# A change to a kernel

A Trainium2 kernel in Tile. Each change is traced through the code before it is run; then its result is given, and at the end why.

## The inputs

From the reference program:

~~~python
kernel_name = 'mk_recurrent_d2_jaxref_r8_9585d6'
~~~

The reference program's inputs, by name, type and shape:

~~~text
L0_attn_x: float32 [4, 512, 128]
L0_attn_Wq: float32 [128, 1024]
L0_attn_Wk: float32 [128, 1024]
L0_attn_Wv: float32 [128, 1024]
L0_attn_Wo: float32 [1024, 128]
L0_attn_betas: float32 [1, 16, 1, 64]
L0_attn_memory0: float32 [1, 16, 64, 64]
L0_attn_z0: float32 [1, 16, 1, 64]
L0_ffn_Wr: float32 [128, 8]
L0_ffn_Wg: float32 [8, 128, 64]
L0_ffn_Wu: float32 [8, 128, 64]
L0_ffn_Wd: float32 [8, 64, 128]
L0_ffn_Sg: float32 [128, 128]
L0_ffn_Su: float32 [128, 128]
L0_ffn_Sd: float32 [128, 128]
L0_ffn_expert_bias: float32 [8]
L1_attn_Wq: float32 [128, 128]
L1_attn_bq: float32 [128]
L1_attn_Wk: float32 [128, 128]
L1_attn_bk: float32 [128]
L1_attn_Wv: float32 [128, 128]
L1_attn_bv: float32 [128]
L1_attn_Wo: float32 [128, 128]
L1_attn_bo: float32 [128]
L1_attn_phase_modulators: float32 [16, 16]
L1_attn_interference_weights: float32 [16]
L1_ffn_wg1: float32 [128, 32]
L1_ffn_bg1: float32 [32]
L1_ffn_wg2: float32 [32, 8]
L1_ffn_w_in: float32 [8, 128, 256]
L1_ffn_w_out: float32 [8, 256, 128]
~~~

## The kernel

This version passes the check below. Parts that the changes do not touch are left out, as marked.

~~~python
import math
from contextlib import ExitStack
from types import SimpleNamespace
import numpy as np
import concourse.bass as bass
import concourse.tile as tile
from concourse import bass_isa, mybir
from concourse.masks import make_identity
from concourse._compat import with_exitstack
F32 = mybir.dt.float32
I32 = mybir.dt.int32
BF16 = mybir.dt.bfloat16
U32 = mybir.dt.uint32
AF = mybir.ActivationFunctionType
ALU = mybir.AluOpType
AX = mybir.AxisListType
PSUM = bass.MemoryType.PSUM
P = 128
B, S, D = 4, 512, 128
NT = 16
EPS = 1e-5
H0, DK, LSEG = 16, 64, 64
NEG = -1e30
SUM_MIN, SUM_MAX = 1e-25, 1e30
# ... lines 25 to 30 stand in the diff
SCALE1 = 1.0 / math.sqrt(D1)
COS_IS_ONE = 2.0**-13
A = 0.48
LIMIT = 0.6
NF = 2
POLY = 6
STRIP = 32
VALUES = 18
HALF = 64
# ... lines 40 to 50 left out
def channel_weights():
    s = LIMIT * np.cos((np.arange(161) + 0.5) * np.pi / 161)
    a = (1 - np.cos((np.arange(81) + 0.5) * np.pi / 81)) / 2
    parts = [np.ones_like(s), *(np.exp(f * A * s) for f in (1, 2)), s * s * s, s * s, s]
    c = np.linalg.lstsq(np.stack(parts, 1), np.exp(np.outer(s, a)), rcond=1e-15)[0]
    return np.polynomial.chebyshev.chebfit(2 * a - 1, c.T, POLY).T
def bc(ap, axis, n):
    shape = list(ap.shape)
    return ap.unsqueeze(axis).to_broadcast(shape[:axis] + [n] + shape[axis:])
class Kernel:
    def __init__(self, ctx, tc, ins, out):
        self.ctx, self.tc, self.nc, self.i, self.out = ctx, tc, tc.nc, ins, out
# ... lines 63 to 65 left out
    def load_first(self, pool, pool_attn, crossed=False):
# ... lines 67 to 70 left out
        self.wr = pool.tile([P, NE], F32, name="wr")
        nc.gpsimd.dma_start(out=self.wr, in_=i["L0_ffn_Wr"])
        self.ebias = pool.tile([P, NE], F32, name="ebias")
# ... lines 74 to 78 left out
        self.sd = pool.tile([P, D], F32, name="sd")
        nc.gpsimd.dma_start(out=self.sd, in_=i["L0_ffn_Sd"])
        self.wg = pool.tile([P, NE, F0], F32, name="wg")
        nc.sync.dma_start(out=self.wg, in_=i["L0_ffn_Wg"].rearrange("e d f -> d e f"))
        self.wu = pool.tile([P, NE, F0], F32, name="wu")
        nc.sync.dma_start(out=self.wu, in_=i["L0_ffn_Wu"].rearrange("e d f -> d e f"))
        self.wd = pool.tile([P, NE // 2, D], F32, name="wd")
# ... lines 86 to 89 left out
        for w in ("Wq", "Wk", "Wv"):
            t = pool_attn.tile([P, H0 * DK], F32, name=f"l0{w}")
            nc.sync.dma_start(out=t, in_=i[f"L0_attn_{w}"])
            self.wqkv.append(t)
        self.wo = pool_attn.tile([P, H0, D], F32, name="l0wo")
# ... lines 95 to 99 left out
        be = i["L0_attn_betas"][0, :, 0].rearrange("(hp a p) v -> a p hp v", a=2, p=2)
        self.gate = pool_attn.tile([P, 4, 2, DK], F32, name="gate")
        for p in range(2):
            for a in range(2):
                for x in range(2):
                    rows, cols = (a, slice(x, 4, 2))
                    if crossed:
                        rows, cols = (a + x) % 2, slice(2 * a, 2 * a + 2)
# ... lines 108 to 111 left out
    def load_memory(self, pool):
# ... lines 113 to 118 left out
        for p in range(2):
# ... lines 120 to 123 left out
            nc.gpsimd.affine_select(
                out=self.cap[half], in_=self.cap[half], pattern=[[1, LSEG]],
                compare_op=ALU.is_ge, fill=NEG, base=0, channel_multiplier=-1,
            )
    def load_memory_any(self, pool):
# ... lines 129 to 137 left out
        self.mask = pool.tile([P, LSEG], F32, name="mask")
        nc.gpsimd.memset(self.mask, 0.0)
        for p in range(2):
            half = self.mask[p * 64 : p * 64 + 64, :]
            nc.gpsimd.affine_select(
                out=half, in_=half, pattern=[[-1, LSEG]], compare_op=ALU.is_ge,
                fill=NEG, base=0, channel_multiplier=1,
# ... lines 145 to 165 left out
    def load_second(self, pool, aside):
        nc, i = self.nc, self.i
        self.w1, self.b1, self.wt, self.bt = {}, {}, {}, {}
        for w in ("q", "k", "v"):
            own = aside.tile([P, D], F32, name=f"l1w{w}")
# ... lines 171 to 180 left out
            if w != "v":
                self.b1[w] = pool.tile([P, 1], F32, name=f"l1b{w}")
                own = i[f"L1_attn_b{w}"].rearrange("(r m d o) -> m r d o", m=4, r=4, o=1)
# ... lines 184 to 194 left out
        for q in range(4):
            for o in range(2):
                rows = slice(o * 64 + q * WL, o * 64 + (q + 1) * WL)
# ... lines 198 to 214 left out
    def load_experts(self, pool):
# ... lines 216 to 222 left out
        self.w_in = pool.tile([P, NE, HF], F32, name="w_in")
        nc.sync.dma_start(out=self.w_in, in_=i["L1_ffn_w_in"].rearrange("e d h -> d e h"))
        self.w_out = pool.tile([P, NE, 2, D], F32, name="w_out")
# ... lines 226 to 238 left out
    def of_batch(self, what, layer, b):
        return self.top.tile([P, 4, P], F32, name=f"{what}{layer}_{b}", tag=f"{what}{b}")
    def normed(self, pool, mv, rstd, layer, n):
        xn = pool.tile([P, D], F32, name=f"xn{layer}_{n}", tag="xn", bufs=4)
        self.vec1(self.nc.vector.tensor_scalar(
            xn, self.x[:, n, :], mv[:, n, 0:1], rstd[:, n : n + 1], ALU.subtract, ALU.mult
        ))
        return xn
    def pin(self, ins):
        return self.tc.keep_in_program_order(ins)
    def mm1(self, *args, **kw):
        return self.pin(self.nc.tensor.matmul(*args, **kw))
    def act1(self, *args, **kw):
        return self.pin(self.nc.scalar.activation(*args, **kw))
    def vec1(self, ins):
        return self.pin(ins)
    def pool1(self, ins):
        return self.pin(ins)
    def dma1(self, out, in_):
        return self.pin(self.nc.sync.dma_start(out=out, in_=in_))
# ... lines 259 to 262 left out
        for at in range(0, 96, 32):
# ... lines 264 to 278 left out
    def norm_ffn0(self, layer, aside=None):
        nc, tc = self.nc, self.tc
        v = nc.vector
        xnT, g0 = ([self.of_batch(w, layer, b) for b in range(B)] for w in ("xnT", "g"))
        with tc.tile_pool(name=f"f0_{layer}", bufs=1) as pool, tc.tile_pool(
            name=f"f0p_{layer}", bufs=1, space=PSUM
        ) as psum:
# ... lines 286 to 300 left out
            def tiles(b):
                return slice(b * 4, b * 4 + 4)
            def name(what, *at):
                return "_".join(map(str, (what, layer) + at))
            def sums(b):
                self.norm_sums(pool, mv, layer, range(b * 4, b * 4 + 4))
            def normed(b):
                xn[b] = [self.normed(pool, mv, rstd, layer, b * 4 + k) for k in range(4)]
# ... lines 309 to 349 left out
                idf = pool.tile([P, 4, 2], F32, name=name("idf", b), tag="idf", bufs=2)
                self.vec1(v.tensor_copy(idf, idx[:, tiles(b), 0:2]))
                at = pool.tile([P, 4, 2, NE], F32, name=name("at", b), tag="at", bufs=2)
# ... lines 353 to 373 left out
                part[b] = pool.tile([96, 4, P], BF16, name=name("part", b), tag="part", bufs=2)
                self.act1(part[b], pt[:96], AF.Copy)
            def down(b, j, h, w):
                if j < 0:
                    eo[b] = psum.tile([P, 4, D], F32, name=name("eo", b), tag="eo", bufs=2)
                for k in range(4):
                    self.mm1(
                        eo[b][:, k, :], lhsT=h[:, k, :], rhs=w,
                        start=(j < 0 and k == 0), stop=(j == NE // 2 - 1 and k == 3),
                    )
                if j == NE // 2 - 1:
                    self.act1(g0[b], eo[b], AF.Silu)
# ... lines 386 to 441 left out
    def attn0(self, xnT, g0, stack, psum, between):
        nc, tc = self.nc, self.tc
        halves = [slice(0, 64), slice(64, 128)]
        self.sums0 = self.late.tile([P, 2, 2, 4], F32, name="sums0")
# ... lines 446 to 461 left out
        def narrow(name):
            return psum.tile([P, S], F32, name=name, tag="t", bufs=2)
# ... lines 464 to 527 left out
        def elu_exp(n, w):
            t = pool.tile([P, 8, 64], F32, name=f"elu{w}{n}", tag=f"elu{w}")
            up = pool.tile([P, 8, 64], F32, name=f"up{w}{n}", tag="up")
# ... lines 531 to 533 left out
        def elu(n, w):
            t, up = seg[n][w]
# ... lines 536 to 576 left out
        def update(n):
            old = self.mz[(n % 8 + 1) % 2 + 1 if n % 8 else 0]
            new = self.mz[n % 2 + 1]
            sk, v = seg[n]["sk"], vone[n % 4]
            ps = wide(f"mu{n}").rearrange("p a (hp c) -> p a hp c", hp=4)[:, :, :, 0 : DK + 1]
            for hp in range(4):
                for a in range(2):
                    for p in range(2):
                        self.mm1(
                            ps[halves[p], a, hp], lhsT=sk[halves[a], hp, p], rhs=v[halves[a], hp, p],
                            start=True, stop=True,
                        )
            self.vec1(nc.vector.tensor_tensor(new, old, ps.rearrange("d a hp v -> d hp a v"), ALU.add))
        def attend(n):
# ... lines 591 to 602 left out
            both = pool.tile([P, 2, 2, 4], F32, name=f"rd{n}", tag="rd")
            sums = both[:, 0]
# ... lines 605 to 611 left out
        def attended(n):
# ... lines 613 to 621 left out
            dst = attT[n // 4][:, :, n % 4].rearrange("p c (u y t) -> p c u y t", u=2, y=4)
# ... lines 623 to 625 left out
        def output(h):
            ps = wide(f"po{h}")
            for c in range(16):
                for p in range(2):
                    self.mm1(
                        ps[:, p, 0:D], lhsT=attT[h][halves[p], c].rearrange("v s x -> v (s x)"),
# ... lines 632 to 636 left out
            sg = pool.tile([P, 2, D], F32, name=f"sg{h}", tag="sg")
            self.vec1(nc.vector.tensor_tensor(sg, ps[:, :, 0:D], gate, ALU.mult))
            nc.gpsimd.tensor_add(self.x[:, two, :], self.x[:, two, :], sg)
        nseg = 8 * B
# ... lines 641 to 659 left out
        for n in range(nseg):
# ... lines 661 to 677 left out
            if not last(n):
                update(n)
            for f, *args in between.get(n - 0.5, []):
# ... lines 681 to 690 left out
            if ahead:
                elu(n + 2, 1)
            for chunk in chunks[1:]:
                chunk()
            if n % 4 == 2 and n > 4:
                output(n // 4 - 1)
            if not nxt:
                attended(n - 1)
# ... lines 699 to 705 stand in the diff
        top = pool.tile([P, NT, 8], F32, name=f"top{layer}")
# ... lines 707 to 712 stand in the diff
            return "_".join(map(str, (what, layer) + at))
        def narrow(what, *at):
            return psum.tile([P, 4, P], F32, name=name(what, *at), tag="t", bufs=2)
        def sums(b):
            self.norm_sums(pool, mv, layer, range(b * 4, b * 4 + 4))
# ... lines 718 to 724 stand in the diff
                self.pin(nc.tensor.transpose(pt[:, k, :], xn[b][k], self.ident))
            xnT[b] = self.of_batch("xnT", layer, b)
            self.act1(xnT[b], pt, AF.Copy)
        def hidden(b):
            pg = narrow("pgr", b)
            self.mm1(pg[:G1], lhsT=self.wg1, rhs=xnT[b], start=True, stop=True)
            hid[b] = pool.tile([G1, 4, P], F32, name=name("gT", b), tag="gT", bufs=2)
            self.act1(hid[b], pg[:G1], AF.Gelu, bias=self.bg1)
        def logits(b):
            lp = narrow("lp", b)[:, :, 0:NE]
            for k in range(4):
                self.mm1(lp[:, k, :], lhsT=hid[b][:, k, :], rhs=self.wg2, start=True, stop=True)
            sm = pool.tile([P, 4], F32, name=name("sm", b), tag="sm", bufs=2)
            self.vec1(v.tensor_reduce(sm, lp, AX.X, ALU.max, negate=True))
            pb = pool.tile([P, 4, NE], F32, name=name("pb", b), tag="pb", bufs=2)
            self.vec1(v.tensor_tensor(pb, lp, bc(sm, 2, NE), ALU.add))
            self.act1(pb, pb, AF.Exp)
            hid[b] = sm, pb
        def chosen(b):
            sm, pb = hid[b]
            self.vec1(v.tensor_reduce(sm, pb, AX.X, ALU.add))
            self.vec1(v.reciprocal(sm, sm))
            self.vec1(v.tensor_mul(pb, pb, bc(sm, 2, NE)))
            for k in range(4):
                n = b * 4 + k
                self.vec1(v.max(top[:, n, :], pb[:, k, :]))
                self.vec1(v.max_index(idx[:, n, :], top[:, n, :], pb[:, k, :]))
            idf = pool.tile([P, 4, 2], F32, name=name("idf", b), tag="idf", bufs=2)
            self.vec1(v.tensor_copy(idf, idx[:, tiles(b), 0:2]))
            at = pool.tile([P, 4, 2, NE], F32, name=name("at", b), tag="at", bufs=2)
# ... lines 755 to 760 stand in the diff
            ps = psum.tile([P, 2, S], F32, name=name("ph", b, e), tag="w", bufs=3)
            for c in range(2):
                self.mm1(
                    ps[:, c], lhsT=self.w_in[:, e, c * P : (c + 1) * P], rhs=xnT[b],
                    start=True, stop=True,
                )
            out[b, e] = pool.tile([P, 2, 4, P], F32, name=name("h", b, e), tag="h", bufs=3)
            self.act1(out[b, e].rearrange("p c k t -> p c (k t)"), ps, AF.Gelu)
        def down(b, e):
            h, eo = out[b, e], narrow("eo", b, e)
            if e == 0:
                acc[b] = self.of_batch("g", layer, b)
            for k in range(4):
                for c in range(2):
                    self.mm1(
                        eo[:, k, :], lhsT=h[:, c, k, :], rhs=self.w_out[:, e, c, :],
                        start=(c == 0), stop=(c == 1),
                    )
            for k in range(4):
                w = gw[:, b * 4 + k, e : e + 1]
                if e == 0:
                    self.vec1(v.tensor_scalar_mul(acc[b][:, k, :], eo[:, k, :], w))
                else:
# ... lines 784 to 804 stand in the diff
        self.pool1(self.nc.gpsimd.tensor_scalar(t, t, 0.5, 0.5, ALU.mult, ALU.add))
        self.pool1(self.nc.gpsimd.tensor_mul(acc, acc, t))
    def cos_turns(self, out, turns, tmp):
        nc = self.nc
        nc.vector.tensor_scalar(tmp, turns, 0.25, MAGIC, ALU.add, ALU.add)
        nc.vector.scalar_tensor_tensor(tmp, tmp, MAGIC, turns, ALU.subtract, ALU.subtract)
        nc.scalar.activation(out, tmp, AF.Sin, bias=self.half_pi[: out.shape[0]], scale=-TWO_PI)
    def scales1(self, pool, keep):
# ... lines 813 to 818 left out
        nc.vector.scalar_tensor_tensor(
            self.scl.rearrange("p h w -> p w h"), self.pm, SCALE1, self.pm, ALU.mult, ALU.mult
        )
        nc.vector.tensor_scalar_mul(self.iw, self.iw, 1.0 / WL)
    def heads1(self, pool, keep):
        nc = self.nc
        of = {}
        for each in (32, WL):
            m = pool.tile([P, 4], F32, name=f"of{each}")
            nc.gpsimd.memset(m, 1.0)
            for at in range(0, P, each * 4):
                part = m[at : at + each * 4]
                nc.gpsimd.affine_select(
                    out=part, in_=part, pattern=[[-each, 4]], compare_op=ALU.is_ge, fill=0.0,
                    base=0, channel_multiplier=1,
                )
                nc.gpsimd.affine_select(
                    out=part, in_=part, pattern=[[each, 4]], compare_op=ALU.is_ge, fill=0.0,
                    base=each - 1, channel_multiplier=-1,
                )
            of[each] = m
        place = self.ident
        for n in (64, 32, 16, 8):
            sum_ = pool.tile([P, n], F32, name=f"place{n}")
            nc.gpsimd.tensor_add(sum_, place[:, 0:n], place[:, n : 2 * n])
            place = sum_
        one, n3 = place[:, 0:1], SCALE1**3
# ... lines 846 to 848 left out
        )):
            nc.gpsimd.tensor_scalar(self.count[:, k : k + 1], one, a, c, ALU.mult, ALU.add)
        big = pool.tile([P, 1], F32, name="bigs")
        nc.gpsimd.tensor_scalar(big, one, BIG, None, ALU.mult)
        nc.gpsimd.tensor_add(self.count[:, 3:4], self.count[:, 3:4], big)
        return of
    def mixing1(self, pool, keep, psum):
# ... lines 856 to 860 left out
        of = self.heads1(pool, keep)
# ... lines 862 to 865 left out
        for j in range(6):
            for k in range(n):
                nc.gpsimd.memset(cw[:, j, k : k + 1], float(w[j, k]))
        row = pool.tile([n, 1], F32, name="row")
        col = pool.tile([P, n], F32, name="col")
        for t, pattern, step in ((row, [[0, 1]], 1), (col, [[1, n]], 0)):
            nc.gpsimd.iota(
                t, pattern=pattern, base=0, channel_multiplier=step,
                allow_small_or_imprecise_dtypes=True,
            )
        own = pool.tile([n, 2, 4, 32], F32, name="own")
        nc.gpsimd.memset(own, 0.0)
        yield
        rows = pool.tile([n, WL, H1], F32, name="rows")
# ... lines 880 to 907 left out
        ps = psum.tile([P, 2, WL * H1], F32, name="ownp", tag="t")
# ... lines 909 to 936 left out
        self.act1(self.gate, self.gate, AF.Tanh, scale=0.5)
    def begin1(self):
# ... lines 939 to 944 left out
        for k in range(2):
            strip = keep.tile([P, VALUES + 4 * H1 * STRIP], F32, name=f"strip{k}")
            nc.gpsimd.memset(strip, 0.0)
            own = strip[:, VALUES:].rearrange("p (k h c) -> p k h c", k=4, h=H1)
# ... lines 949 to 951 left out
            self.sets1.append((strip, own, lin, keep.tile([P, 4], F32, name=f"ones{k}")))
        self.first1, self.second1 = (
            [keep.tile([P, 4, S], F32, name=f"{w}{mm}") for mm in range(2)]
            for w in ("first", "second")
        )
        self.third1 = keep.tile([P, 4, S], F32, name="third")
        self.now1, self.banks1, self.inv1, self.prod1 = {}, {}, {}, {}
    def prepare1(self, b, xnT, psum, tag):
        nc, pool, toks = self.nc, self.a1q, xnT[b]
        strip, own, lin, ones = self.sets1[b % 2]
        norms = self.bounds[:, 0 : 2 * B * H1].rearrange("p (a b h) -> p a b h", a=2, b=B)
        now = self.now1.setdefault(b, {})
        now.update(strip=strip, lin=lin, ones=ones)
        feat = self.feat.rearrange("p h k (j d) -> p (h k) j d", d=D1)
        def spare(what):
            return pool.tile([P, S], F32, name=f"{what}{b}", tag="left", bufs=2)
# ... lines 968 to 973 left out
        def tokens(w):
# ... lines 975 to 987 left out
            def rest(ps):
# ... lines 989 to 1046 left out
                dram = now["parts" + w] = self.a1d.tile(
                    [P, 2, 4, S], BF16, name=f"{w}d{b}", tag=f"{w}d"
                )
# ... lines 1050 to 1171 left out
        at = VALUES + (k * H1 + h) * STRIP - 9 * slot
# ... lines 1173 to 1179 left out
        src, row, full = now["table"], 4 * S, 8 * S
# ... lines 1181 to 1202 left out
        quads, first, third = (
            t[:, two] for t in (self.second1[mm], self.first1[mm], self.third1)
        )
# ... lines 1206 to 1211 left out
    def bank1(self, b, mm):
        now, psum = self.now1[b], self.a1p
        def pe():
# ... lines 1215 to 1218 left out
            for x, src in enumerate((self.second1[mm], self.first1[mm], self.third1)):
                for r in range(4):
                    for o in range(2):
                        rows = slice(o * HALF, (o + 1) * HALF)
# ... lines 1223 to 1233 left out
    def sums1(self, b, mm):
        psum = self.a1p
# ... lines 1236 to 1246 left out
        def rest(ps):
# ... lines 1248 to 1253 left out
    def quotients1(self, b, mm, x):
        psum = self.a1p
        def pe():
            out = []
            for o in range(2):
                ps = psum.tile([P, S], F32, name=f"mix{b}_{mm}_{x}_{o}", tag="mix", bufs=2)
                rows = slice(o * 64, o * 64 + 64)
# ... lines 1261 to 1266 left out
        def rest(out):
# ... lines 1268 to 1278 left out
    def output1(self, b, g1):
        nc, psum = self.nc, self.a1p
# ... lines 1281 to 1289 left out
        def rest(po):
            y = self.a1.tile([P, 4, D], F32, name=f"y{b}", tag="pr1", bufs=2)
# ... lines 1292 to 1323 left out
    def end1(self, b, g1):
        nc, pool, psum = self.nc, self.a1, self.a1p
# ... lines 1326 to 1336 left out
        def begun(k):
# ... lines 1338 to 1342 left out
        def sums(half):
# ... lines 1344 to 1353 left out
        def mix(k):
# ... lines 1355 to 1359 left out
            for x in range(2):
                for o in range(2):
                    rows = slice(o * 64, o * 64 + 64)
                    self.mm1(
                        ps[o][:, x], lhsT=self.to_mix[rows, x, 1].rearrange("p q r -> p (q r)"),
                        rhs=inv[rows, k], start=True, stop=True,
# ... lines 1366 to 1371 left out
        def output(k):
            po, t = out[k // 2][:, k % 2, 0:D], prods[k]
            for x in range(2):
                for o in range(2):
                    self.mm1(
# ... lines 1377 to 1379 left out
            r = pool.tile([P, D], F32, name=f"re{k}", tag="re", bufs=1)
            self.vec1(v.tensor_mul(r, po, g1[b][:, k]))
            self.vec1(v.tensor_add(y[:, k], r, y[:, k]))
            self.dma1(self.tiles_of(self.out, b * 4 + k), y[:, k])
        for k in range(4):
            begun(k)
        for f, k in (
            (sums, 0), (inverse, 0), (sums, 1), (inverse, 1), (mix, 0), (inverse, 2), (mix, 1),
# ... lines 1388 to 1390 left out
    def scores1(self, i, psum, tag, bufs):
# ... lines 1392 to 1397 left out
        for r in range(4):
            rows = slice(r % 2 * HALF, r % 2 * HALF + HALF)
            self.mm1(
                out[r // 2][:, r % 2], lhsT=now["k", m][rows, r // 2, k * P : (k + 1) * P],
                rhs=now["q", m][rows, r // 2], start=True, stop=True,
            )
        return out
    def function1(self, i, f, src, place=None):
        out = []
        for pair in range(2):
            if place is not None:
                t = place[:, 2 * pair : 2 * pair + 2]
            else:
                t = self.a1.tile([P, 2, S], F32, name=f"e{f}_{i}_{pair}", tag=f"e{f}", bufs=4)
            if f == 0:
                self.act1(t, src[pair], AF.Exp, scale=SCALE1 * A)
            elif i and pair and i % 16 in RELIEVED[i // 16 == B - 1]:
                self.vec1(self.nc.vector.tensor_mul(t, src[pair], src[pair]))
            else:
                self.act1(t, src[pair], AF.Square)
            out.append(t)
        return out
    def opening1(self, psum, tag, bufs):
        for m in range(3):
# ... lines 1422 to 1428 stand in the diff
            name="a1p", bufs=1, space=PSUM
        ) as self.a1p:
            pool, psum = self.a1, self.a1p
            def scores(i):
                return self.scores1(i, psum, "s", 2)
            function = self.function1
            accs = {}
            def over_keys(i, f, ex):
                b, m, k = i // 16, i // 4 % 4, i % 4
                if k == 0 and f == 0:
                    accs[b, m] = psum.tile([P, S], F32, name=f"acc{b}_{m}", tag="acc", bufs=2)
                for r in range(4):
                    self.mm1(
# ... lines 1442 to 1446 left out
            def bank0(b, m):
                t = pool.tile([P, S], F32, name=f"bank0_{b}_{m}", tag="bank0", bufs=3)
                self.vec1(nc.vector.tensor_scalar(
                    t, accs.pop((b, m)), self.now1[b]["ones"][:, m : m + 1], None, ALU.add
                ))
                self.banks1[b, m, 0] = t
            def mixing(b, t):
                if t in (1, 5, 6, 11) and b == 0:
                    return None
                den, first, second, last = (9, 12, 13, 14) if b == B - 1 else (10, 13, 14, 15)
                return {
                    1: lambda: self.sums1(b - 1, 1), 5: lambda: self.quotients1(b - 1, 1, 0),
                    6: lambda: self.quotients1(b - 1, 1, 1), 11: lambda: self.output1(b - 1, g1),
# ... lines 1460 to 1463 left out
            def evicted(waiting):
                return [(rest, evict[0](ps) if evict else ps) for ps, rest, *evict in waiting]
            n = B * 16
# ... lines 1467 to 1469 left out
            def put(table, at, *what):
                table.setdefault(at, []).append(what)
            for fb in range(B):
                at = fb * 16
                for mm, load, two, other, three, four in (
                    (0, -5, (-1, 0), 1, (0, 2), (4, 6)) if fb else (0, 0, (1, 2), 1, (3, 4), (6, 7)),
                    (1, 1, (7, 9), 9, (9, 10), (11, 12 if fb == B - 1 else 13)),
                ):
                    for what in ("first", "second"):
                        put(loads, at + load, fb, mm, what)
                    put(loads, at + other, fb, mm, "third")
                    for half in range(2):
                        put(quads, at + two[half], fb, mm, half)
                        put(cubes, at + three[half], fb, mm, 0, half)
                        put(cubes, at + four[half], fb, mm, 1, half)
            waiting, late = [], []
# ... lines 1486 to 1491 stand in the diff
                    m = t // 4 + (3 if i == 2 else 2)
                    if i != 6 and b + m // 4 < B:
                        self.operands1(b + m // 4, m % 4)
                for which in loads.get(i, []):
                    self.loaded1(*which)
                nxt = i + 1 < n
                for f, e in enumerate((first, second)):
# ... lines 1499 to 1504 left out
                chunks = [mixing(b, t)] + [
                    x for fb, at in ((b + 1, t), (b + 2, t - 16)) if fb < B
                    for x in self.prepared1(fb, xnT, psum, ("mix", 2)).get(at, [])
                ]
                waiting = [(pe(), *more) for pe, *more in filter(None, chunks)]
                for f in late:
                    f()
                if b == B - 1 and t in (3, 11):
                    large[t // 8]()
                late = [f for f in [rest(x) for rest, x in ready] if f]
# ... lines 1515 to 1523 left out
            bank0(B - 1, 3)
            self.end1(B - 1, g1)
        return flag
    def attn0_any(self, xnT, g0):
        nc, tc = self.nc, self.tc
        with tc.tile_pool(name="a0c", bufs=2) as pool, tc.tile_pool(
            name="a0cp", bufs=2, space=PSUM
        ) as psum:
            nc.scalar.activation(self.gate, self.gate, AF.Sigmoid)
            vone = []
            for k in range(3):
                t = pool.tile([P, 4, 2, DK + 1], F32, name=f"vone{k}", bufs=1)
                nc.gpsimd.memset(t[:, :, :, DK : DK + 1], 1.0)
                vone.append(t)
            n_seg = 0
            for b in range(B):
                mz = self.mz0
                for g in range(2):
                    qT, kT, vT, sqT = self.project0_any(pool, psum, xnT, b, g)
# ... lines 1543 to 1550 left out
                    for p in range(2):
                        n, half = b * 4 + g * 2 + p, slice(p * 64, p * 64 + 64)
                        po = psum.tile([P, D], F32, name=f"po{n}", tag="proj")
# ... lines 1554 to 1561 left out
    def project0_any(self, pool, psum, xnT, b, g):
        nc = self.nc
        outs = []
        for wi, w in enumerate(self.wqkv):
            dst = pool.tile([P, 32, 64], F32, name=f"pj{b}_{g}_{wi}", tag=f"pj{wi}")
# ... lines 1567 to 1604 left out
        nc.vector.tensor_reduce(nmx, pr, AX.X, ALU.max, negate=True)
# ... lines 1606 to 1684 left out
    def project1_any(self, xnT, keep):
        nc, tc = self.nc, self.tc
        self.qk = {}
        with tc.tile_pool(name="p1", bufs=1) as pool, tc.tile_pool(
# ... lines 1689 to 1715 left out
    def attn1_any(self, g1):
        nc, tc = self.nc, self.tc
        tag = "c"
        with tc.tile_pool(name=f"a1{tag}", bufs=2) as pool, tc.tile_pool(
# ... lines 1720 to 1738 left out
    def head1(self, pool, psum, name, n, b, h, comb):
        nc = self.nc
        u, rows = h // 4, slice((h % 4) * 32, (h % 4) * 32 + D1)
        ps = psum.tile([P, S], F32, name=f"s{name}", tag="s")
        nc.tensor.matmul(
            ps, lhsT=self.qk["q"][rows, u, n, :],
            rhs=self.qk["k"][rows, u, b * 4 : b * 4 + 4, :], start=True, stop=True,
        )
        acc = pool.tile([P, S], F32, name=f"acc{name}", tag="acc")
        for w0 in range(0, WL, WC):
            part = f"{name}_{w0}"
            ex = pool.tile([P, WC, S], F32, name=f"ex{part}", tag="ex", bufs=3)
            den = pool.tile([P, WC], F32, name=f"den{part}", tag="den")
            scl = self.scl[:, h, w0 : w0 + WC]
            nc.vector.tensor_tensor(ex, bc(ps, 1, WC), bc(scl, 2, S), ALU.mult)
            tu = pool.tile([P, WC, S], F32, name=f"tu{part}", tag="tu", bufs=1)
            tm = pool.tile([P, WC, S], F32, name=f"tm{part}", tag="tm", bufs=1)
            nc.scalar.activation(
                tu, ex, AF.Square, scale=math.sqrt(KERR / (2.0 * math.pi))
# ... lines 1758 to 1760 left out
            nmx = pool.tile([P, WC], F32, name=f"nmx{part}", tag="nmxc")
            nc.vector.tensor_reduce(nmx, ex, AX.X, ALU.max, negate=True)
# ... lines 1763 to 1769 left out
            for w in range(WC):
                if w0 + w == 0:
                    nc.vector.tensor_scalar_mul(acc, ex[:, w, :], den[:, w : w + 1])
                else:
                    nc.vector.scalar_tensor_tensor(
                        acc, ex[:, w, :], den[:, w : w + 1], acc, ALU.mult, ALU.add
                    )
        pt = psum.tile([P, 4, P], F32, name=f"pt{name}", tag="pt")
        for k in range(4):
            nc.tensor.transpose(pt[:, k, :], acc[:, k * P : (k + 1) * P], self.ident)
# ... lines 1780 to 1789 left out
    def run(self):
        nc, tc, ctx = self.nc, self.tc, self.ctx
        self.top = ctx.enter_context(tc.tile_pool(name="top", bufs=1))
        self.eps = self.top.tile([P, 1], F32, name="eps")
        nc.vector.memset(self.eps, EPS)
        self.half_pi = self.top.tile([P, 1], F32, name="half_pi")
        nc.vector.memset(self.half_pi, math.pi / 2.0)
        self.ident = self.top.tile([P, P], F32, name="ident")
        make_identity(nc, self.ident)
        self.iota = self.top.tile([P, NE], F32, name="iota")
        nc.gpsimd.iota(
            self.iota, pattern=[[1, NE]], base=0, channel_multiplier=0,
            allow_small_or_imprecise_dtypes=True,
        )
        self.x = self.top.tile([P, NT, D], F32, name="x")
        late = self.late = ctx.enter_context(tc.tile_pool(name="late", bufs=1))
        with tc.tile_pool(name="wf1", bufs=1) as wf1, tc.tile_pool(name="f1", bufs=1) as f1:
            stack = ExitStack()
            w0 = stack.enter_context(tc.tile_pool(name="w0", bufs=1))
            with tc.tile_pool(name="wf0", bufs=1) as wf0:
                self.load_first(wf0, w0, True)
                xnT, g0 = self.norm_ffn0(0, lambda pool, psum: self.mixing1(pool, late, psum))
# ... lines 1812 to 1818 stand in the diff
                    21: [(first.turned, 0), (first.normed, 1)],
                    22: [(first.turned, 1), (first.hidden, 0), (first.hidden, 1)],
                    23: [(first.logits, 0), (first.logits, 1), (first.chosen, 0)],
                    30.5: [(first.up, 0, 0)],
                })
                second, prep = ExitStack(), []
                def begin():
                    stack.close()
                    keep, a1q, dram = (
                        tc.tile_pool(name="a1k", bufs=1, side="right"),
                        tc.tile_pool(name="a1q", bufs=1, side="right"),
                        tc.tile_pool(name="a1d", bufs=2, space=bass.MemoryType.DRAM),
                    )
                    self.keep1, self.a1q, self.a1d = map(second.enter_context, (keep, a1q, dram))
                    self.begin1()
                    steps = self.prepare1(0, first.xnT, psum, ("t", 2))
                    for at, each in steps.items():
                        prep.extend(each if at == 0 else [each] if each else [])
                    ahead = self.prepare1(1, first.xnT, psum, ("t", 2))
                    prep.extend([ahead[-7]])
                def prepare():
                    each = prep.pop(0)
                    for pe, rest, *evict in each if isinstance(each, list) else [each]:
                        ps = pe()
                        after = rest(evict[0](ps) if evict else ps)
# ... lines 1844 to 1861 stand in the diff
            self.run_any()
    def run_any(self):
        tc = self.tc
        with tc.tile_pool(name="wf1c", bufs=1) as wf1:
            self.load_experts(wf1)
            with tc.tile_pool(name="w0c", bufs=1) as w0:
                self.load_first(w0, w0)
                self.load_memory_any(w0)
                xnT, g0 = self.norm_ffn0(2)
                self.attn0_any(xnT, g0)
            with tc.tile_pool(name="f1c", bufs=1) as pool, tc.tile_pool(
                name="f1cp", bufs=1, space=PSUM
            ) as psum:
                first = self.begin_ffn1(pool, psum, 3)
                for b in range(B):
                    first.sums(b)
                first.scale(0, B)
                for b in range(B):
                    for f in ("normed", "turned", "hidden", "logits", "chosen"):
                        getattr(first, f)(b)
                self.ffn1(first, {})
                for b in range(B):
                    self.gate1(pool, first.acc[b], f"c{b}")
        with tc.tile_pool(name="keep", bufs=1) as keep:
            with tc.tile_pool(name="l2c", bufs=1) as pool:
                self.scales1(pool, keep)
                self.load_second_any(pool, keep)
                self.project1_any(first.xnT, keep)
            self.attn1_any(first.acc)
@with_exitstack
def kernel_body(ctx: ExitStack, tc: tile.TileContext, ins: dict, out: bass.AP):
    Kernel(ctx, tc, ins, out).run()
_OUTS = [((4, 512, 128), "float32")]
def kernel(**inputs):
# ... lines 1896 to 1900 left out
    for name in inputs:
        a = _np.ascontiguousarray(inputs[name])
        arrays[f"in_{name}_dram"] = a
        args[name] = nc.dram_tensor(
# ... lines 1905 to 1914 left out
~~~

## The check

Each version is built for the chip and then run in the instruction-level simulator with its race detector on. The run must end, and the outputs must be finite and agree with the reference within bounds. A version can fail by a data race, a semaphore race, a deadlock, NaN or inf, wrong values, a read of memory that it has not written, or a refusal by the build. The simulator fills memory that was never written with NaN and refuses most reads of bytes that still belong to an earlier tile. Tile gives a tile its slot at its first write; tiles of one tag take their slots in the order in which the code first writes them, while other ready work may be reordered; a deadlock over slots is found when the kernel is built.

## Change 1, to the kernel above

~~~diff
--- before.py
+++ after.py
@@ -25,6 +25,7 @@
 CUT = 600.0
 NE, F0 = 8, 64
 HF, G1 = 256, 32
+ROOM = 64
 H1, D1, WL = 16, 8, 16
 WC = 8
 KERR = 2.7e-18 * 1000000.0
@@ -699,7 +700,7 @@
             for f, *args in between.get(n, []):
                 f(*args)
         return [lambda: attended(nseg - 1), lambda: output(2 * B - 1)]
-    def begin_ffn1(self, pool, psum, layer):
+    def begin_ffn1(self, pool, psum, layer, rooms=False):
         nc, v = self.nc, self.nc.vector
         mv = pool.tile([P, NT, 2], F32, name=f"mv{layer}")
         rstd = pool.tile([P, NT], F32, name=f"rstd{layer}")
@@ -707,6 +708,28 @@
         idx = pool.tile([P, NT, 8], U32, name=f"idx{layer}")
         gw = pool.tile([P, NT, NE], F32, name=f"gw{layer}")
         xnT, acc, xn, hid, out = {}, {}, {}, {}, {}
+        parts, picked, place, ids, rows, sent, got = {}, {}, {}, {}, {}, {}, {}
+        if rooms:
+            ones = pool.tile([P, P], F32, name="ones1", tag="xr", bufs=1)
+            nc.gpsimd.memset(ones, 1.0)
+            nc.gpsimd.affine_select(
+                out=ones, in_=ones, pattern=[[1, P]], compare_op=ALU.is_ge, fill=0.0,
+                base=-1, channel_multiplier=-1,
+            )
+            before = pool.tile([P, P], BF16, name="before")
+            nc.gpsimd.tensor_copy(before, ones)
+            places = pool.tile([P, ROOM], F32, name="places")
+            nc.gpsimd.iota(
+                places, pattern=[[1, ROOM]], base=1, channel_multiplier=0,
+                allow_small_or_imprecise_dtypes=True,
+            )
+            base = pool.tile([P, 4], F32, name="base")
+            nc.gpsimd.iota(
+                base, pattern=[[ROOM, 4]], base=-1, channel_multiplier=0,
+                allow_small_or_imprecise_dtypes=True,
+            )
+        def chooses(b):
+            return rooms and b > 0
         def tiles(b):
             return slice(b * 4, b * 4 + 4)
         def name(what, *at):
@@ -718,7 +741,22 @@
         def scale(first, end):
             self.norm_scale(mv, rstd, slice(first * 4, end * 4))
         def normed(b):
-            xn[b] = [self.normed(pool, mv, rstd, layer, b * 4 + k) for k in range(4)]
+            x4 = pool.tile([P, 4, D], F32, name=name("xn", b), tag="xn", bufs=1)
+            for k in range(4):
+                n = b * 4 + k
+                self.vec1(v.tensor_scalar(
+                    x4[:, k], self.x[:, n, :], mv[:, n, 0:1], rstd[:, n : n + 1],
+                    ALU.subtract, ALU.mult,
+                ))
+            xn[b] = [x4[:, k] for k in range(4)]
+            if not chooses(b):
+                return
+            part = parts[b] = pool.tile([P, 3, 4, D], BF16, name=name("xp", b), tag="xp", bufs=2)
+            rest = pool.tile([P, 4, D], F32, name=name("xr", b), tag="xr", bufs=1)
+            self.act1(part[:, 0], x4, AF.Copy)
+            self.pool1(nc.gpsimd.tensor_sub(rest, x4, part[:, 0]))
+            self.act1(part[:, 1], rest, AF.Copy)
+            self.pool1(nc.gpsimd.tensor_sub(part[:, 2], rest, part[:, 1]))
         def turned(b):
             pt = narrow("lnt", b)
             for k in range(4):
@@ -755,6 +793,13 @@
             self.vec1(v.tensor_tensor(
                 at, bc(bc(self.iota, 1, 2), 1, 4), bc(idf, 3, NE), ALU.is_equal
             ))
+            if chooses(b):
+                mask = pool.tile([P, 4, NE], BF16, name=name("mask", b), tag="mask", bufs=2)
+                self.vec1(v.tensor_add(mask, at[:, :, 0], at[:, :, 1]))
+                gates = self.late.tile([P, 4, 2], F32, name=name("gates", b))
+                self.vec1(v.tensor_copy(gates, top[:, tiles(b), 0:2]))
+                picked[b] = at, idf, mask, gates
+                return
             self.vec1(v.tensor_mul(at, at, bc(top[:, tiles(b), 0:2], 3, NE)))
             self.vec1(v.tensor_add(gw[:, tiles(b), :], at[:, :, 0], at[:, :, 1]))
         def up(b, e):
@@ -784,21 +829,97 @@
                     self.vec1(v.scalar_tensor_tensor(
                         acc[b][:, k, :], eo[:, k, :], w, acc[b][:, k, :], ALU.mult, ALU.add
                     ))
+        def placed(b):
+            at, idf, mask, _ = picked[b]
+            ps = psum.tile([P, 4, NE], F32, name=name("pn", b), tag="t", bufs=2)
+            self.mm1(ps, lhsT=before, rhs=mask, start=True, stop=True)
+            t = place[b] = pool.tile([P, 4, NE], F32, name=name("place", b), tag="place", bufs=2)
+            self.vec1(v.scalar_tensor_tensor(t, ps, 1.0, mask, ALU.add, ALU.mult))
+            self.vec1(v.tensor_mul(at, at, bc(t, 2, 2)))
+            own = pool.tile([P, 4, 2], F32, name=name("own", b), tag="own", bufs=2)
+            self.vec1(v.tensor_reduce(own, at, AX.X, ALU.add))
+            many = pool.tile([P, 4, 2], F32, name=name("many", b), tag="many", bufs=1)
+            self.vec1(v.tensor_scalar(many, own, float(ROOM), 4 * SUM_MAX, ALU.is_gt, ALU.mult))
+            seen = self.sums0[:, 0].rearrange("p x y -> p (x y)")
+            self.vec1(v.tensor_tensor(
+                seen, seen, many.rearrange("p k c -> p (k c)"), ALU.max
+            ))
+            self.vec1(v.scalar_tensor_tensor(own, own, float(ROOM), bc(base, 2, 2), ALU.min, ALU.add))
+            self.vec1(v.scalar_tensor_tensor(own, idf, 4.0 * ROOM, own, ALU.mult, ALU.add))
+            ids[b] = self.late.tile([P, 4, 2], U32, name=name("ids", b))
+            self.vec1(v.tensor_copy(ids[b], own))
+        def send(b, k):
+            if k == 0:
+                sent[b] = self.second1[b % 2].rearrange("p k (e s) -> p (k e) s", e=2).rearrange(
+                    "p e (k s) -> p e k s", k=4
+                )
+                rows[b] = self.rooms.tile([NE * 4 * ROOM, D], F32, name=name("rows", b))
+            one = pool.tile([P, NE, ROOM], BF16, name=name("one", b, k), tag="one", bufs=2)
+            self.vec1(v.tensor_tensor(
+                one, bc(places, 1, NE), bc(place[b][:, k], 2, ROOM), ALU.is_equal
+            ))
+            ps = psum.tile([P, NE, ROOM], F32, name=name("px", b, k), tag="t", bufs=2)
+            for part in range(3):
+                self.mm1(ps, lhsT=parts[b][:, part, k], rhs=one, start=(part == 0), stop=(part == 2))
+            self.act1(sent[b][:, :, k], ps, AF.Copy)
+        def up2(b, i):
+            ps = psum.tile([P, 2, 2, 4 * ROOM], F32, name=name("ph", b, i), tag="w", bufs=3)
+            for e in range(2):
+                for c in range(2):
+                    self.mm1(
+                        ps[:, e, c], lhsT=self.w_in[:, 2 * i + e, c * P : (c + 1) * P],
+                        rhs=sent[b][:, 2 * i + e], start=True, stop=True,
+                    )
+            out[b, i] = pool.tile([P, 2, 2, 4 * ROOM], F32, name=name("h", b, i), tag="h", bufs=3)
+            self.act1(out[b, i], ps, AF.Gelu)
+        def down2(b, i):
+            h, eo = out[b, i], narrow("eo", b, i)
+            for e in range(2):
+                for j in range(2):
+                    for c in range(2):
+                        self.mm1(
+                            eo[:, 2 * e + j], lhsT=h[:, e, c, j * P : (j + 1) * P],
+                            rhs=self.w_out[:, 2 * i + e, c, :], start=(c == 0), stop=(c == 1),
+                        )
+            t = pool.tile([P, 4, D], F32, name=name("eg", b, i), tag="eg", bufs=2)
+            self.vec1(v.tensor_copy(t, eo))
+            dst = rows[b].rearrange("(g p) d -> p g d", p=P)
+            self.dma1(dst[:, 4 * i : 4 * i + 4], t)
+        def fetch(b, pool=None):
+            both = got[b] = [
+                pool.tile([P, 4, D], F32, name=name("row", b, c), tag="pr1", bufs=2) if pool
+                else self.first1[0][:, c].rearrange("p (k d) -> p k d", k=4) for c in range(2)
+            ]
+            for c in range(2):
+                for k in range(4):
+                    self.pool1(nc.gpsimd.indirect_dma_start(
+                        both[c][:, k], None, rows[b],
+                        bass.IndirectOffsetOnAxis(ap=ids[b][:, k, c : c + 1], axis=0),
+                    ))
+        def joined(b):
+            acc[b] = self.of_batch("g", layer, b)
+            for c in range(2):
+                self.vec1(v.tensor_tensor(
+                    got[b][c], got[b][c], bc(picked[b][3][:, :, c], 2, D), ALU.mult
+                ))
+            self.vec1(v.tensor_add(acc[b], *got[b]))
         return SimpleNamespace(**{f.__name__: f for f in (
-            sums, scale, normed, turned, hidden, logits, chosen, up, down
+            sums, scale, normed, turned, hidden, logits, chosen, up, down,
+            placed, send, up2, down2, fetch, joined,
         )}, xnT=xnT, acc=acc)
     def ffn1(self, first, between, begun=False):
         late = None
         for b in range(B):
-            for e in range(NE):
+            up, down = (first.up2, first.down2) if begun and b else (first.up, first.down)
+            for e in range(NE // 2 if begun and b else NE):
                 if not (begun and late is None):
-                    first.up(b, e)
+                    up(b, e)
                 for f, *args in between.get((b, e), []):
                     f(*args)
                 if late:
-                    first.down(*late)
-                late = b, e
-        first.down(*late)
+                    late[0](*late[1:])
+                late = down, b, e
+        late[0](*late[1:])
     def gate1(self, pool, acc, name):
         t = pool.tile([P, 4, D], F32, name=f"th{name}", tag="pr1", bufs=2)
         self.act1(t, acc, AF.Tanh, scale=0.5)
@@ -1422,7 +1543,7 @@
             self.operands1(0, m)
         e0 = self.function1(0, 0, self.scores1(0, psum, tag, bufs), self.third1)
         self.e1 = e0, self.function1(0, 1, e0, self.first1[1])
-    def attn1(self, xnT, g1):
+    def attn1(self, xnT, g1, rest):
         nc, tc = self.nc, self.tc
         flag = self.late.tile([P, 1], I32, name="flag")
         with tc.tile_pool(name="a1", bufs=2) as self.a1, tc.tile_pool(
@@ -1486,6 +1607,9 @@
             large = self.large1(flag)
             for i in range(n):
                 b, t = i // 16, i % 16
+                if i in rest:
+                    f, of, *own = rest[i]
+                    f(of, *((pool,) if own else ()))
                 if t == 12:
                     self.gate1(pool, g1[b], b)
                 if t % 4 == 2:
@@ -1812,7 +1936,10 @@
                 self.load_memory(w0)
             self.load_experts(wf1)
             with tc.tile_pool(name="ap", bufs=1, space=PSUM) as psum:
-                first = self.begin_ffn1(f1, psum, 1)
+                self.rooms = ctx.enter_context(
+                    tc.tile_pool(name="rooms", bufs=1, space=bass.MemoryType.DRAM)
+                )
+                first = self.begin_ffn1(f1, psum, 1, True)
                 left = self.attn0(xnT, g0, stack, psum, {
                     18: [(first.sums, 0)], 19: [(first.sums, 1)],
                     20: [(first.scale, 0, 2), (first.normed, 0)],
@@ -1844,18 +1971,32 @@
                         if after:
                             after()
                 between = {
-                    (0, 1): [(first.sums, 2)], (0, 2): [(left[0],), (first.chosen, 1)], (0, 3): [(left[1],), (begin,)],
-                    (0, 4): [(first.sums, 3)], (0, 5): [(first.scale, 2, 4), (first.normed, 2)],
-                    (0, 6): [(first.turned, 2), (first.normed, 3)],
-                    (0, 7): [(first.turned, 3), (first.hidden, 2)],
-                    (1, 0): [(first.hidden, 3)], (1, 1): [(first.logits, 2), (first.logits, 3)],
-                    (1, 2): [(first.chosen, 2)], (1, 4): [(first.chosen, 3)],
+                    (0, 1): [(first.sums, 2), (first.chosen, 1)],
+                    (0, 2): [(left[0],), (first.placed, 1)], (0, 3): [(left[1],), (begin,)],
+                    (0, 4): [(first.sums, 3), (first.scale, 2, 4), (first.normed, 2), (first.send, 1, 0)],
+                    (0, 5): [(first.turned, 2), (first.normed, 3), (first.send, 1, 1)],
+                    (0, 6): [(first.hidden, 2), (first.turned, 3), (first.send, 1, 2)],
+                    (0, 7): [(first.hidden, 3), (first.send, 1, 3)],
+                    (1, 0): [(first.logits, 2), (first.logits, 3), (first.chosen, 2)],
+                    (1, 1): [(first.placed, 2), (first.chosen, 3)],
+                    (1, 2): [(first.send, 2, 0), (first.send, 2, 1)],
+                    (1, 3): [(first.send, 2, 2), (first.send, 2, 3)],
+                    (2, 0): [(first.placed, 3)],
+                    (2, 1): [(first.send, 3, 0), (first.send, 3, 1)],
+                    (2, 2): [(first.send, 3, 2), (first.fetch, 1)],
+                    (2, 3): [(first.send, 3, 3)],
+                    (3, 1): [(first.joined, 1)],
                 }
                 for k in range(14):
-                    between[1 + (5 + k) // NE, (5 + k) % NE] = [(prepare,)]
-                between[B - 1, NE - 1] = [(self.opening1, psum, "w", 3)]
+                    at = (0, 5 + k) if k < 3 else (1 + (k - 3) // 4, (k - 3) % 4)
+                    between[at].append((prepare,)) if at in between else between.update({at: [(prepare,)]})
+                at = B - 1, NE // 2 - 1
+                between.setdefault(at, []).append((self.opening1, psum, "w", 3))
                 self.ffn1(first, between, True)
-        flag = self.attn1(first.xnT, first.acc)
+        flag = self.attn1(first.xnT, first.acc, {
+            1: (first.fetch, 2, True), 5: (first.joined, 2),
+            6: (first.fetch, 3, True), 10: (first.joined, 3),
+        })
         second.close()
         over = nc.values_load(flag[0:1, 0:1], min_val=0, max_val=1)
         with tc.If(over > 0):
~~~

### Trace

1. The diff, in order.
   - `ROOM = 64` is added.
   - `begin_ffn1` gains `rooms`, with tiles `ones1` (tag `xr`, bufs 1), `before`, `places` and `base`.
   - `normed` makes one `[P,4,D]` tile, tag `xn`, bufs 1. For b > 0 it also makes `part` (`[P,3,4,D]` BF16, tag `xp`, bufs 2) and `rest` (tag `xr`, bufs 1).
   - `chosen` adds `mask` and a `gates` tile in `late`, and returns early for b > 0.
   - New functions are `chooses`, `placed`, `send`, `up2`, `down2`, `fetch` and `joined`. They use PSUM tags `t` (2) and `w` (3), SBUF tags `place`, `own`, `many`, `one`, `h`, `eg`, `pr1`, an `ids` tile in `late`, a `g` tile of `of_batch`, DRAM `rows`, and the borrowed `second1` and `first1[0]`.
   - `ffn1` uses pairs of experts for b > 0.
   - `attn1` takes `rest`, `run` opens the DRAM pool `rooms`, and the `between` table is rewritten.

2. `before` and `placed`. The select keeps 1.0 where `-1 - p + m >= 0`, so before[p, m] = 1 for p < m. The matmul gives for token m the number of earlier tokens of the 128-token tile on that expert; `(ps + 1) * mask` makes ranks from 1. The operands are 0 and 1 in BF16, so the counts are exact. The output is 4*8 = 32 fp32 columns, inside one bank. Closed.

3. Is an index of `ids` out of bounds? `base` is -1, 63, 127, 191. A rank is at least 1 and is cut to 64. With idf = 7 and k = 3 the maximum is 7*256 + 191 + 64 = 2046 + 1 = 2047; the minimum is 0 + 1 - 1 = 0. `rows` has 8*4*64 = 2048 rows. Closed by `ALU.min` with `float(ROOM)`.

4. Does the layout of `sent` match `rows`? `second1` is `[P,4,512]`, split into e of 2 by 256, so `[P,8,4,64]`. `send` writes `[:, :, k]`, that is `[P,8,64]`, from `ps` of 512 fp32, one bank. `down2` at pair i writes groups 4i to 4i+3, each of 128 rows; expert 2i+e with half j is group 4i+2e+j, and row e*256 + j*128 + p agrees with `ids`. Closed. `second1` exists from `begin` at (0,3), and the first `send` stands at (0,4).

5. Tags with few slots under the new schedule, `xn` first. `normed(2)` stands at (0,4), its transposes at (0,5), and `normed(3)` is listed after `turned(2)` in (0,5). The single slot's readers are `turned(2)` and the first copy and first subtract of `normed(2)`, all written earlier. Closed by that list order. `at`, `idf` and `mask` at bufs 2: chosen 1 (0,1), placed 1 (0,2), chosen 2 (1,0), placed 2 then chosen 3 (1,1), placed 3 (2,0). At chosen 3 the slot needed is that of b = 1, already consumed. Closed.

6. `xp`, bufs 2. `chooses(0)` is false, so the tiles are parts[1], parts[2], parts[3], and parts[3] takes the slot of parts[1]. First writes: parts[1] in attention at slot 21, parts[2] at (0,4), parts[3] at (0,5). Readers of parts[1], after the two subtracts of `normed(1)`: `self.mm1(ps, lhsT=parts[b][:, part, k], ...)` in send(1,0) at (0,4), send(1,1) at (0,5) after `normed(3)`, send(1,2) at (0,6), send(1,3) at (0,7). Question: is the first write of parts[3] therefore placed before three readers of the tile whose slot it needs? Yes; that write, `self.act1(part[:, 0], x4, AF.Copy)`, can start only once send(1,3)'s matmuls have run, since a tile's release depends on all its accessors.

7. Can the scheduler simply run the sends first? All matmuls and ACT instructions here go through `mm1` and `act1`, which call `keep_in_program_order`. In ACT program order the copy into parts[3] precedes `self.act1(sent[b][:, :, k], ps, AF.Copy)` of send(1,1), send(1,2) and send(1,3). These evictions free the PSUM tiles of tag `t`, bufs 2.

8. Do the matmuls of send(1,3) need such an eviction? The printed `t` tiles from (0,5) on are lnt2 (`turned(2)`), px1_1, then pgr2, lnt3, px1_2 at (0,6) and pgr3 and px1_3 at (0,7), with any from `prepare` between. The eviction of lnt2 is written before `normed(3)` and can run. px1_1's eviction is behind the blocked copy, as are those of pgr2, lnt3 and px1_2. With two slots px1_3 cannot have one while px1_1, pgr2 and the others wait, so its matmuls cannot be issued.

9. The circle is closed: the ACT copy into parts[3] waits for the release of parts[1]; that release waits for the send(1,3) matmuls; these wait for a `t` slot; the slot waits for an ACT eviction kept behind the copy. The wait is independent of timing or data. It would not arise from `normed(2)` at (0,4), because parts[2] has the free second slot. `hidden(2)` adds another edge of the same kind: its GELU also sits behind the copy on ACT.

10. Could the b = 0 trips of `ffn1` dissolve it? `up(0, e)` and `down(0, e)` add further `act1` evictions of tag `w` after the copy, so PE stalls there too; none of them releases parts[1]. `ScalarE` queues are strict FIFO by the Trainium skill's PSUM page, so the blocked copy holds everything after it on that engine.

11. Remaining places, briefly. `fetch` for batch 1 at (2,2) follows all `down2(1, i)`: `down2(1,3)` is traced in the trip (2,0), after the table entry there, and before (2,2). GpSimd issues the indirect loads, the engine the skill names for them, and DRAM tile accesses carry tracked dependencies. The overflow mark goes into `sums0[:, 0]`, `[P,8]`, after `left[0]` at (0,2). How `large1` reads it is left out. The full SBUF total cannot be formed from the printed lines.

12. Weighing: indices, ranks and layouts close. The slot cycle on `xp` with bufs 2 follows from the printed `between` order and holds on every schedule that keeps the pinned order, so it is expected to be found when the kernel is built. A space refusal remains possible but unsupported. The forecast is a deadlock.

Verdict before the run: it deadlocks (chance of passing: 6 in 100).

### Result

The version deadlocked.

~~~text
DeadlockException: Deadlock detected!
Tile xp_1_3_5909 (needed by I-5911, InstActivation from kernel.py::253) is waiting for a slot of tag 'xp' of pool 'f1' (bufs=2); all of that tag's slots are held by xp_1_1_4349, xp_1_2_5865.
Tile lnt_1_3_5954 (needed by I-5955, InstMatmult from kernel.py::763) is waiting for a slot of tag 't' of pool 'ap' (bufs=2); all of that tag's slots are held by pgr_1_2_5950, px_1_1_1_5917.
If the tiles on a line above must be live at the same time, raise bufs= for their tag or give some of them another tag.
  line 2052, in kernel: with tile.TileContext(nc) as tc:
~~~

## Trying a fix

Step 6 found it, with steps 7 to 9: xp_1_3 is the tile of parts[3], its two slots are held by xp_1_1 and xp_1_2, and the matmult at line 763, writing lnt_1_3, waits behind px_1_1_1 and pgr_1_2. A repair must put send(1, 3) before normed(3); moving the entry costs no space, unlike a third buffer.

~~~diff
--- before.py
+++ after.py
@@ -1975,7 +1975,7 @@
                     (0, 2): [(left[0],), (first.placed, 1)], (0, 3): [(left[1],), (begin,)],
                     (0, 4): [(first.sums, 3), (first.scale, 2, 4), (first.normed, 2), (first.send, 1, 0)],
-                    (0, 5): [(first.turned, 2), (first.normed, 3), (first.send, 1, 1)],
-                    (0, 6): [(first.hidden, 2), (first.turned, 3), (first.send, 1, 2)],
-                    (0, 7): [(first.hidden, 3), (first.send, 1, 3)],
+                    (0, 5): [(first.turned, 2), (first.send, 1, 1)],
+                    (0, 6): [(first.hidden, 2), (first.send, 1, 2), (first.send, 1, 3), (first.normed, 3)],
+                    (0, 7): [(first.turned, 3), (first.hidden, 3)],
                     (1, 0): [(first.logits, 2), (first.logits, 3), (first.chosen, 2)],
                     (1, 1): [(first.placed, 2), (first.chosen, 3)],
~~~

All four sends of batch 1 are now written before parts[3], so its ACT copy waits only on earlier work. turned(2) still precedes normed(3) for the single xn slot, and turned(3) and hidden(3) still precede logits(3) at (1, 0). No tile or byte is added. The remaining risk is a second fault in the left-out parts, such as another slot cycle, the space total or the reading of sums0, which the deadlock could have hidden. Chance of passing: 77 in 100.

The patched version passed the check.

The run confirms that listing `(first.normed, 3)` after `(first.send, 1, 3)` cures the deadlock; the patched version was not run on a chip. The two entries were moved together with `turned(3)`, and no run tested either move alone. It gives up the place of batch 3's normalisation among batch 1's sends, and keeps every part of the change. `bufs=3` for `xp` is another place to mend, at 3*4*128*2 = 3072 more bytes per partition, untried. It would give each of the three tiles its own slot, so "A repair must put send(1, 3) before normed(3)" is too strong.

## Why change 1 failed

The rule comes from the slot rule of the check and the pinning in `act1` and `mm1`: the first write of a rotating tile waits for every use of the tile whose slot it takes. A use written later does no harm if it can run ahead of that write. If it needs an eviction, or other work, pinned behind that write, no order satisfies both. Before the change `normed` made no split. Only transposes read `xn`, whose tag had four buffers, and `turned` of one batch stood before `normed` of the next.

On a chip. The build stops while the instructions are being ordered, so no program exists and nothing reaches a chip.

The trace in hindsight. The forecast was right, by the right cause. Steps 6 to 9 decided it. Step 8 is right that px1_3 cannot have a slot, but does not name the first to stop: that is the transpose into `lnt_1_3`, and PE order then blocks px1_2 and px1_3. Its list of printed `t` tiles is incomplete: `down` takes `eo` through `narrow`, so `eo` of (0, 4) stands between px1_1 and pgr2, and `eo` of (0, 5) after px1_2. Step 10 is false about `down(0, e)`: its `eo` has tag `t`, not `w`, and is emptied by `vec1`, not `act1`; only `up(0, e)` adds `act1` evictions of tag `w`. Its appeal to the engine's FIFO queue is also not what stops the build: the pin in `act1` keeps the later evictions behind the copy, while ready work without a pin may be reordered. Step 7's "All matmuls" passes over the transposes in `turned`, which are pinned by `self.pin` directly; the order it claims holds for them too. Step 5 closed `xn` rightly, and the patched version keeps `turned(2)` before `normed(3)`. Step 3's bounds hold. Step 4's `e*256 + j*128 + p` counts from the first row of the pair; in `rows` the row is (2i + e)*256 + j*128 + p, which agrees with `ids`. Step 11 left `large1` and the space total to unprinted lines. The patched version adds no tile and passed, which settles the space total for it; the pass does not show how `large1` reads the mark.

To carry over. When a stage that fills a rotating tile is moved in the program order, list the tile's first writes against the last uses of the tile whose slot it takes. For each use that comes later, check whether anything it needs, such as an eviction, is pinned behind that write.
